# A change to a kernel

A Trainium2 kernel in raw Bass. Each change is traced through the code before it is run; then its result is given, and at the end why.

## The inputs

From the reference program:

~~~python
kernel_name = 'mk_gnn_resnorm_d2_gnn_r8_679d80'
~~~

The reference program's inputs, by name, type and shape:

~~~text
x: float32 [12500, 64]
src: int32 [400000]
dst: int32 [400000]
L0_gnn_W1: float32 [128, 128]
L0_gnn_b1: float32 [128]
L0_gnn_W2: float32 [128, 64]
L0_gnn_b2: float32 [64]
L1_gnn_W1: float32 [64, 64]
L1_gnn_b1: float32 [64]
L1_gnn_W2: float32 [64, 64]
L1_gnn_b2: float32 [64]
~~~

## The kernel

This version passes the check below. Parts that the changes do not touch are left out, as marked.

~~~python
import concourse.bass as bass
from concourse import mybir
from contextlib import ExitStack
P = 128
N_NODES, CH, HID = 12500, 64, 128
N_EDGES = 400000
NBLK = -(-N_NODES // P)
LAST = N_NODES - (NBLK - 1) * P
NC = NBLK * CH
LOGW = 12
W = 1 << LOGW
SORTED = P * W
NODE_BITS = 14
LOW = (1 << NODE_BITS) - 1
REAL = 0x20000000
PAD = 0x30000000
TILES = 16
NCH = -(-N_EDGES // (P * TILES))
NCH += NCH % 2
NT = NCH * TILES
HALF = TILES // 2
GROUPS = TILES // 4
CREDIT = 8
BIG = 1.5e38
PAD_VALUE = 2.0 ** -31
EPS = 1e-5
DB = 256
NDB = NBLK * P // DB
BUCKETS = NBLK * NDB
BCOLS = -(-BUCKETS // P)
MOST = P
MOST_SAME = 16
SB = 7
SRC_GROUP = 14
PARTS = [9, 9] + [8] * 10
SPLIT = 2048.0
PAIRS = NBLK // 2
PPI = 7
SIGNS = 8
def gnn(nc, x, src, dst, w1, b1, w2, b2, cw1, cb1, cw2, cb2, out):
    f32, bf16, i32, f16 = mybir.dt.float32, mybir.dt.bfloat16, mybir.dt.int32, mybir.dt.float16
    ALU, ACT, AX = mybir.AluOpType, mybir.ActivationFunctionType, mybir.AxisListType
    ctx = ExitStack()
    with ctx:
        def sb(name, shape, dt):
            return ctx.enter_context(nc.sbuf_tensor(name, shape, dt))
        def sem(name):
            return ctx.enter_context(nc.semaphore(name))
        def dram(name, shape, dt):
            return nc.dram_tensor(name, shape, dt, kind="Internal").ap()
        d_a = dram("table_a", (NBLK * P, HID), f32)
        d_b = dram("table_b", (NBLK * P, HID), f32)
        d_h = dram("table_h", (NBLK * P, CH), f32)
        d_keys = dram("sorted_keys", (SORTED // CH, CH), f32)
        d_sub = dram("sub_heads", (P, CH), f32)
        d_head = dram("heads", (P, 1), f32)
        d_last = dram("last_keys", (P, 1), f32)
        d_keep = dram("keep", (1, SORTED), bf16)
        d_pen = dram("penalty", (1, SORTED), bf16)
        d_rows = dram("scan_rows", (NT * P, CH), f32)
        d_count = dram("edge_counts", (NDB, P, NBLK * DB // 2), bf16)
        X = sb("X", [P, NC], f32)
        NE = N_EDGES // P
        EX = sb("EX", [P, NC], f32)
        HP = sb("HP", [P, NC], f32)
        arena = sb("arena", [P, 2 * W], f32)
        keyb = [arena[:, 0:W], arena[:, W:2 * W]]
        TMP = arena[:, 0:NC]
        U = sb("U", [P, 15872], f32)
        idx_lo = U[:, 0:NT].bitcast(i32)
        idx_hi = U[:, NT:2 * NT].bitcast(i32)
        at = 2 * NT
        msk_all = U[:, at:at + TILES * P].bitcast(bf16)
        msk = [msk_all[0:CH, k * TILES * P:(k + 1) * TILES * P] for k in range(2)]
        at += TILES * P
        keep = U[:, at:at + W // 2].bitcast(bf16)
        pen = U[:, at + W // 2:at + W].bitcast(bf16)
        vS = U[:, at:at + BCOLS * P // 2].bitcast(bf16)
        at += BCOLS * P // 2
        vD = U[:, at:at + BCOLS * P // 2].bitcast(bf16)
        at += BCOLS * P // 2
        one_s = U[:, at:at + 7 * P].bitcast(bf16).rearrange("p (j u n) -> p j u n", j=7, u=2)
        at += 7 * P
        one_d = U[:, at:at + 7 * DB].bitcast(bf16).rearrange("p (j u n) -> p j u n", j=7, u=2)
        assert at + 7 * DB <= 15872
        CT = max(PARTS) * SB * DB // 4
        ct = [U[:, k * CT:(k + 1) * CT].bitcast(mybir.dt.float8e4) for k in range(3)]
        ct_load = [U[:, k * CT:(k + 1) * CT].bitcast(bf16) for k in range(3)]
        ctile = arena[:, 0:7 * SRC_GROUP * DB // 4].bitcast(mybir.dt.float8e4).rearrange("p (g n) -> p g n", g=7)
        ctile_out = arena[:, 0:7 * SRC_GROUP * DB // 4].bitcast(bf16).rearrange("p (g n) -> p g n", g=7)
        parts = arena[:, 0:NC].bitcast(f16).rearrange("p (c n) -> p c n", n=P)
        room = sb("room", [P, 2 * TILES * CH], f32)
        outr = room[:, :].rearrange("p (k n) -> p k n", k=2)
        stage = room[:, 0:PPI * P]
        stageT = room[:, PPI * P:2 * PPI * P]
        sums = room[:, 0:2 * PPI * P]
        R = sb("R", [P, 2, 512], f32)
        S = sb("S", [CH, 2, 512], f32)
        stg = sb("stg", [P, 2, 2 * TILES], i32)
        ident = sb("ident", [P, P], f32)
        shift = sb("shift", [P, P], f32)
        wrap = sb("wrap", [P, P], f32)
        w_ab = sb("w_ab", [P, 4 * P], f32)
        w1b = sb("w1b", [P, HID], f32)
        w2s = sb("w2s", [HID, CH], f32)
        b1r = sb("b1r", [1, 4 * P], f32)
        ones1 = sb("ones1", [1, P], f32)
        b2b = sb("b2b", [P, CH], f32)
        w_cv = sb("w_cv", [P, 3 * P], f32)
        b_cv = sb("b_cv", [P, 3 * CH], f32)
        low_cv = sb("low_cv", [P, 3], f32)
        pcol = sb("pcol", [P, 1], i32)
        bit = sb("bit", [P, SIGNS], i32)
        sgn = sb("sgn", [P, SIGNS], f32)
        flip = sb("flip", [P, SIGNS], f32)
        qi = sb("qi", [P, NBLK], i32)
        q = qi[:, :].bitcast(f32)
        subh = sb("subh", [P, CH], f32)
        headb = sb("headb", [P, P], f32)
        prevk = sb("prevk", [P, 1], f32)
        prevh = sb("prevh", [P, 1], i32)
        r1 = sb("r1", [P, NBLK], f32)
        i1 = sb("i1", [P, NBLK], i32)
        i2 = sb("i2", [P, NBLK], i32)
        cle = sb("cle", [P, NBLK + 1], f32)
        cnt = sb("cnt", [P, NBLK], f32)
        some = sb("some", [P, NBLK], f32)
        endr = sb("endr", [P, NBLK], i32)
        e0 = sb("e0", [P, NBLK], i32)
        e1 = sb("e1", [P, NBLK], i32)
        e2 = sb("e2", [P, NBLK], i32)
        e3 = sb("e3", [P, NBLK], i32)
        dinv = sb("dinv", [P, NBLK], f32)
        deg = sb("deg", [P, NBLK], f32)
        e_deg = sb("e_deg", [P, NBLK], f32)
        qbi = sb("qbi", [P, BCOLS], i32)
        qb = qbi[:, :].bitcast(f32)
        bit_on = sb("bit_on", [P, 7, BCOLS], i32)
        iota_i = sb("iota_i", [P, DB], i32)
        iota_r = sb("iota_r", [P, DB], bf16)
        ones_b = sb("ones_b", [P, 1], bf16)
        ones_c = sb("ones_c", [P, 1], f32)
        zrow = sb("zrow", [1, P], bf16)
        orow = sb("orow", [1, 512], bf16)
        join = sb("join", [P, CH], f32)
        fl = sb("fl", [P, 4], f32)
        flag = sb("flag", [1, 1], i32)
        top = sb("top", [P, 1], f32)
        row1 = sb("row1", [1, P], f32)
        one1 = sb("one1", [1, 1], f32)
        expo = sb("expo", [P, 1], i32)
        scale = sb("scale", [P, 1], f32)
        unscale = sb("unscale", [P, 1], f32)
        mu = sb("mu", [P, NBLK], f32)
        sd = sb("sd", [P, NBLK], f32)
        ps = ctx.enter_context(nc.psum_tensor("ps", [P, 8, 512], f32))
        psf = ps[:, :, :].rearrange("p b n -> p (b n)")
        cleared, made, setup_done = sem("cleared"), sem("constants_made"), sem("setup_done")
        ld_x, ld_e, ld_w, ld_cw = sem("x_loaded"), sem("edges_loaded"), sem("weights_loaded"), sem("conv_weights_loaded")
        e_copied = sem("edges_copied")
        staged, t_turned, t_evac, t_proj, t_copied, t_stored = (sem(n) for n in (
            "nodes_staged", "nodes_turned", "turned_copied", "projected", "projection_copied", "tables_stored"))
        turn_in, turned, odd_copied = sem("keys_to_turn"), sem("keys_turned"), sem("odd_banks_copied")
        heads_ready, masks_ready = sem("heads_ready"), sem("masks_ready")
        keys_out, back_in, masks_out = sem("keys_stored"), sem("heads_loaded"), sem("masks_stored")
        rows1_chosen, rows2_chosen, counts_ready, shifted = (sem(n) for n in (
            "sub_head_rows_chosen", "key_rows_chosen", "counts_ready", "counts_shifted"))
        g_sub, g_key, order_done = sem("sub_heads_gathered"), sem("key_rows_gathered"), sem("order_done")
        gath = [[sem(f"message_rows_gathered_{k}_{h}") for h in range(2)] for k in range(2)]
        gath_cv = [[sem(f"feature_rows_gathered_{k}_{h}") for h in range(2)] for k in range(2)]
        staged_idx = sem("indices_staged")
        t_ready, relu_done, m_ready, scan_done, o_ready, out_copied, out_free = (sem(n) for n in (
            "messages_summed", "relu_done", "columns_ready", "scanned", "rows_turned", "rows_copied", "rows_stored"))
        msk_in = [sem("mask_loaded_0"), sem("mask_loaded_1")]
        outd = [sem("rows_out_0"), sem("rows_out_1")]
        h_staged = sem("conv_nodes_staged")
        g_end, h_ready, h_out = sem("ends_gathered"), sem("features_ready"), sem("features_stored")
        var_ready, deg_ready, rooted = sem("variance_ready"), sem("degree_ready"), sem("rooted")
        shifted_down, exped, sum_ready, logged, out_ready = (sem(n) for n in (
            "logits_shifted", "exponentiated", "sum_ready", "logarithm_done", "output_ready"))
        stored = sem("output_stored")
        flag_in, flag_ready = sem("overflows_found"), sem("path_chosen")
        starts_ready, g_pairs, b_shifted, b_turned, b_copied, b_ready = (sem(n) for n in (
            "bucket_rows_chosen", "bucket_rows_gathered", "buckets_aligned", "buckets_turned", "buckets_copied", "bucket_columns_ready"))
        cols_made = sem("bucket_numbers_made")
        hot_ready, count_ready, count_copied, count_free = (sem(n) for n in (
            "one_hots_ready", "counts_summed", "counts_copied", "counts_stored"))
        c_out = [sem(f"counts_out_{g}") for g in range(7)]
        deg_summed, degrees_done = sem("degrees_summed"), sem("degrees_done")
        top_ready, top_row, top_one, top_all = (sem(n) for n in (
            "partition_maxima", "maxima_turned", "maximum_found", "maximum_spread"))
        parts_ready, acc_ready, acc_copied, joined, sb_done = (sem(n) for n in (
            "parts_ready", "block_summed", "block_sums_copied", "block_joined", "block_done"))
        ct_in = [sem(f"counts_in_{k}") for k in range(3)]
        ct_used = sem("counts_used")
        passed = {e.engine: sem(f"passed_{n}") for n, e in (("sp", nc.sync), ("pool", nc.gpsimd), ("pe", nc.tensor), ("act", nc.scalar))}
        plan = [("both", L, 1 << d) for L in range(1, LOGW) for d in range(L - 1, -1, -1)]
        plan.append(("flip", LOGW, 0))
        plan += [("up", LOGW, 1 << d) for d in range(LOGW - 1, -1, -1)]
        for L in range(LOGW + 1, LOGW + 8):
            plan += [("flip", L, 0), ("turn", L, 0)]
            plan += [("up", L, 1 << d) for d in range(L - LOGW - 1, -1, -1)]
            plan.append(("turn", L, 0))
            plan += [("up", L, 1 << d) for d in range(LOGW - 1, -1, -1)]
        turn_from = [n % 2 for n, e in enumerate(plan) if e[0] == "turn"]
        KEY_BUF = len(plan) % 2
        NTURN = len(turn_from)
        TURNS = [0, NTURN + 1, 2 * NTURN + 1]
        QCOLS = [NBLK, BCOLS, NBLK]
        QUERIED = [0, NBLK, NBLK + BCOLS]
        STEPS = PAIRS // PPI
        by_tile = keyb[1 - KEY_BUF].rearrange("p (q f) -> p q f", q=P)
        def hold(eng, *waits):
            for signal, value in waits:
                eng.wait_ge(signal, value)
            eng.sem_inc(passed[eng.engine], 1)
        block = ctx.enter_context(nc.Block())
        @block.sync
        def _(sp):
            sp.wait_ge(cleared, 1)
            sp.dma_start(X[:, 0:(NBLK - 1) * CH].rearrange("p (c d) -> p c d", d=CH),
                         x[0:(NBLK - 1) * P, :].rearrange("(c p) d -> p c d", p=P)).then_inc(ld_x, 16)
            sp.dma_start(X[0:LAST, (NBLK - 1) * CH:NC], x[(NBLK - 1) * P:, :]).then_inc(ld_x, 16)
            for h in range(2):
                sp.dma_start(w_ab[h * CH:(h + 1) * CH, h * P:(h + 1) * P], w1[0:CH, :]).then_inc(ld_w, 16)
                sp.dma_start(w1b[h * CH:(h + 1) * CH, :], w1[CH:2 * CH, :]).then_inc(ld_w, 16)
                sp.dma_start(b1r[0:1, h * P:(h + 1) * P], b1[None, :]).then_inc(ld_w, 16)
            sp.dma_start(w2s[:], w2).then_inc(ld_w, 16)
            sp.dma_start(b2b[:], b2.partition_broadcast(P)).then_inc(ld_w, 16)
            for k, (w, b) in enumerate(((cw1, cb1), (cw1, cb1), (cw2, cb2))):
                for h in range(2):
                    sp.dma_start(w_cv[h * CH:(h + 1) * CH, k * P + h * CH:k * P + (h + 1) * CH], w).then_inc(ld_cw, 16)
                sp.dma_start(b_cv[:, k * CH:(k + 1) * CH], b.partition_broadcast(P)).then_inc(ld_cw, 16)
            def load_edges():
                for n, e in enumerate((src, dst)):
                    sp.dma_start(EX[:, n * NE:(n + 1) * NE], e.rearrange("(p w) -> p w", p=P).bitcast(f32)).then_inc(ld_e, 16)
            load_edges()
            A_v = d_a.rearrange("(k c p) d -> k p c d", p=P, c=2 * PPI)
            B_v = d_b.rearrange("(k c p) d -> k p c d", p=P, c=2 * PPI)
            nA = 2 * PPI * HID
            with sp.Fori(0, STEPS, 1) as k:
                for n, table in enumerate((A_v, B_v)):
                    sp.wait_ge(t_copied, k * 2 + (n + 1))
                    sp.dma_start(table[bass.ds(k, 1)].rearrange("o p c d -> (o p) c d"),
                                 HP[:, n * nA:(n + 1) * nA].rearrange("p (c d) -> p c d", d=HID)).then_inc(t_stored, 16)
            def sort_io(k):
                sp.wait_ge(heads_ready, k + 1)
                sp.dma_start(d_keys.rearrange("(p a) b -> p (a b)", p=P), keyb[KEY_BUF]).then_inc(keys_out, 16)
                sp.dma_start(d_sub, subh[:]).then_inc(keys_out, 16)
                sp.dma_start(d_head, subh[:, 0:1]).then_inc(keys_out, 16)
                sp.dma_start(d_last, keyb[KEY_BUF][:, W - 1:W]).then_inc(keys_out, 16)
                sp.wait_ge(keys_out, k * 64 + 64)
                sp.dma_start(headb[:], d_head.rearrange("p o -> (p o)").partition_broadcast(P)).then_inc(back_in, 16)
                if k == 1:
                    later = d_keys.rearrange("a b -> (a b)")[MOST_SAME:MOST_SAME + (P - 1) * W]
                    sp.dma_start(keyb[1 - KEY_BUF][0:P - 1, :], later.rearrange("(p w) -> p w", w=W)).then_inc(back_in, 16)
                else:
                    sp.dma_start(prevk[1:P, :], d_last[0:P - 1, :]).then_inc(back_in, 16)
                    sp.wait_ge(masks_ready, k // 2 + 1)
                    rows, t = (d_pen, pen) if k == 0 else (d_keep, keep)
                    sp.dma_start(rows.rearrange("o (p w) -> (o p) w", p=P), t).then_inc(masks_out, 16)
                    sp.wait_ge(masks_out, k // 2 * 16 + 16)
            sort_io(0)
            sp.wait_ge(order_done, 1)
            load_edges()
            sort_io(1)
            sp.sem_inc(count_free, CREDIT)
            with sp.Fori(0, NDB, 1) as d:
                for g in range(7):
                    hold(sp, (count_copied, d * 49 + (g * 7 + 7 + CREDIT)))
                    half = SRC_GROUP * DB // 2
                    sp.dma_start(d_count[bass.ds(d, 1), :, g * half:(g + 1) * half].rearrange("o p n -> (o p) n"),
                                 ctile_out[:, g, :]).then_inc(c_out[g], 16)
                    if g:
                        sp.wait_ge(c_out[g - 1], d * 16 + 16)
                        sp.sem_inc(count_free, 1)
                sp.wait_ge(c_out[6], d * 16 + 16)
                sp.sem_inc(count_free, 1)
            def pass_io(mask_row, chunks_before):
                def load(c, k):
                    cols = mask_row[bass.ds(c * (TILES * P), TILES * P)]
                    sp.dma_start(msk[k], cols.partition_broadcast(CH)).then_inc(msk_in[k], 16)
                load(0, 0)
                load(1, 1)
                rows = d_rows.rearrange("(c p k) d -> c p (k d)", p=P, k=TILES)
                with sp.Fori(0, NCH // 2, 1) as i:
                    for k in range(2):
                        c = i * 2 + k
                        g = (chunks_before + c) * GROUPS
                        sp.wait_ge(scan_done, g + (CREDIT + GROUPS))
                        load(c + 2, k)
                        if k == 1:
                            sp.wait_ge(outd[0], (chunks_before + c + 1) * 8)
                            sp.sem_inc(out_free, 1)
                        sp.wait_ge(out_copied, g + (CREDIT + GROUPS))
                        sp.dma_start(rows[bass.ds(c, 1)].rearrange("o p n -> (o p) n"), outr[:, k, :]).then_inc(outd[k], 16)
                    sp.wait_ge(outd[1], (i * 2 + (chunks_before + 2)) * 8)
                    sp.sem_inc(out_free, 1)
                landed = (chunks_before + NCH) * 8 + (chunks_before + NCH) // NCH * 16
                if isinstance(landed, int):
                    sp.wait_ge(msk_in[0], landed)
                    sp.wait_ge(msk_in[1], landed)
                else:
                    hold(sp, (msk_in[0], landed), (msk_in[1], landed))
            sp.sem_inc(out_free, CREDIT)
            pass_io(d_pen[0, :], 0)
            sp.wait_ge(flag_ready, 1)
            general = sp.value_load(flag[0:1, 0:1])
            with sp.If(general > 0):
                load_edges()
                sort_io(2)
                with sp.Fori(0, 3, 1) as r:
                    sp.wait_ge(h_ready, r + 1)
                    sp.dma_start(d_h.rearrange("(c p) d -> p c d", p=P),
                                 HP[:, :].rearrange("p (c d) -> p c d", d=CH)).then_inc(h_out, 16)
                    pass_io(d_keep[0, :], (r + 1) * NCH)
            with sp.Else():
                sp.wait_ge(degrees_done, 1)
                NP = len(PARTS)
                with sp.Fori(0, 3, 1) as r, sp.Fori(0, NDB // SB, 1) as nb:
                    n = r * SB + nb
                    for a, width in enumerate(PARTS):
                        s0 = sum(PARTS[:a])
                        sp.wait_ge(ct_used, n * NP + (a - 2 + CREDIT))
                        row = d_count[bass.ds(nb * SB, SB), :, s0 * DB // 2:(s0 + width) * DB // 2]
                        sp.dma_start(ct_load[a % 3][:, 0:SB * width * DB // 2].rearrange("p (d n) -> p d n", d=SB),
                                     row.rearrange("d p n -> p d n")).then_inc(ct_in[a % 3], 16)
            sp.wait_ge(stored, 32)
        @block.gpsimd
        def _(pool):
            pool.wait_ge(cleared, 1)
            nc.gpsimd.iota(pcol[:], [[0, 1]], base=0, channel_multiplier=1).then_inc(made, 1)
            nc.gpsimd.iota(qi[:], [[P, NBLK]], base=0, channel_multiplier=1).then_inc(made, 1)
            nc.gpsimd.iota(qbi[:], [[P, BCOLS]], base=0, channel_multiplier=1).then_inc(made, 1)
            nc.gpsimd.iota(iota_i[:], [[1, DB]], base=0, channel_multiplier=0).then_inc(made, 1)
            for t, base, step in ((ident, 0, -1), (shift, 1, -1)):
                nc.gpsimd.affine_select(out=t[:], in_=t[:], compare_op=ALU.not_equal, fill=1.0, base=base,
                                        pattern=[[step, P]], channel_multiplier=1).then_inc(made, 1)
            nc.gpsimd.affine_select(out=wrap[:], in_=wrap[:], compare_op=ALU.not_equal, fill=1.0, base=-(P - 1),
                                    pattern=[[P, P]], channel_multiplier=1).then_inc(made, 1)
            for half, fill in ((0, 1.0), (1, 1.0 / SPLIT)):
                pool.wait_ge(made, 7 + half)
                nc.gpsimd.affine_select(out=join[:], in_=join[:], compare_op=ALU.not_equal, fill=fill, base=-half * CH,
                                        pattern=[[-1, CH]], channel_multiplier=1).then_inc(made, 1)
            def gather(dst, table, index, signal):
                nc.gpsimd.indirect_dma_start(dst, None, table, bass.IndirectOffsetOnAxis(ap=index, axis=0)).then_inc(signal, 16)
            def search_rows(k):
                pool.wait_ge(rows1_chosen, k + 1)
                pool.wait_ge(keys_out, k * 64 + 64)
                for c in range(QCOLS[k]):
                    gather(HP[:, c * CH:(c + 1) * CH], d_sub, i1[:, c:c + 1], g_sub)
                pool.wait_ge(rows2_chosen, k + 1)
                for c in range(QCOLS[k]):
                    gather(HP[:, c * CH:(c + 1) * CH], d_keys, i2[:, c:c + 1], g_key)
            pool.wait_ge(t_stored, 32 * STEPS)
            search_rows(0)
            search_rows(1)
            key_rows = d_keys.rearrange("(a t) b -> a (t b)", t=2)
            for h in range(2):
                pool.wait_ge(starts_ready, h + 1)
                for c in range(BCOLS // 2):
                    for n, index in enumerate((i1, i2)):
                        o = c * 2 * P + n * P
                        gather(EX[:, o:o + P], key_rows, index[:, h * BCOLS // 2 + c:h * BCOLS // 2 + c + 1], g_pairs)
            pool.wait_ge(cols_made, 1)
            nc.gpsimd.iota(EX[:, 0:BCOLS * P].bitcast(i32), [[1, BCOLS * P]], base=REAL >> 15,
                           channel_multiplier=0).then_inc(cols_made, 1)
            def pass_gather(chunks_before, lots, width, per):
                with pool.Fori(0, NCH // 2, 1) as i:
                    for k in range(2):
                        c = i * 2 + k
                        used = t_ready if lots == 2 else m_ready
                        pool.wait_ge(used, (chunks_before + c) * GROUPS + (CREDIT - GROUPS))
                        for n in range(lots):
                            lst = (idx_lo[:, bass.ds(c * TILES, TILES)], idx_hi[:, bass.ds(c * TILES, TILES)])[n] \
                                if lots == 2 else idx_lo[:, bass.ds(c * TILES, TILES)]
                            nc.gpsimd.tensor_copy(stg[:, k, n * TILES:(n + 1) * TILES], lst).then_inc(staged_idx, 1)
                        hold(pool, (staged_idx, c * lots + (lots if lots == 2 else per)))
                        for t in range(TILES):
                            for n in range(lots):
                                at = (k * lots + n) * TILES * width + t * width
                                gather(arena[:, at:at + width], ((d_b, d_a)[n] if lots == 2 else d_h),
                                       stg[:, k, n * TILES + t:n * TILES + t + 1],
                                       (gath if lots == 2 else gath_cv)[k][t // HALF])
            def ends(passes):
                stored_rows = passes * NCH + CREDIT
                if isinstance(stored_rows, int):
                    pool.wait_ge(out_free, stored_rows)
                else:
                    hold(pool, (out_free, stored_rows))
                for c in range(NBLK):
                    gather(EX[:, c * CH:(c + 1) * CH], d_rows, endr[:, c:c + 1], g_end)
            pool.wait_ge(order_done, 2)
            pass_gather(0, 2, HID, 0)
            ends(1)
            pool.wait_ge(flag_ready, 1)
            general = pool.value_load(flag[0:1, 0:1])
            with pool.If(general > 0):
                search_rows(2)
                pool.wait_ge(order_done, 3)
                with pool.Fori(0, 3, 1) as r:
                    hold(pool, (h_out, r * 16 + 16))
                    pass_gather((r + 1) * NCH, 1, CH, r * NCH + (2 * NCH + 1))
                    ends(r + 2)
            with pool.Else():
                pool.wait_ge(flag_ready, 1)
        @block.scalar
        def _(act):
            act.wait_ge(ld_x, 32)
            nA = 2 * PPI * HID
            with act.Fori(0, STEPS, 1) as k:
                nc.scalar.copy(stage[:], X[:, bass.ds(k * (PPI * P), PPI * P)]).then_inc(staged, 1)
                act.wait_ge(t_turned, k + 1)
                nc.scalar.copy(stageT[:], psf[:, 0:PPI * P]).then_inc(t_evac, 1)
                for h in range(2):
                    act.wait_ge(t_proj, k * 2 + (h + 1))
                    nc.scalar.copy(HP[:, h * nA:(h + 1) * nA], psf[:, h * 2048:h * 2048 + nA]).then_inc(t_copied, 1)
                act.wait_ge(t_stored, k * 32 + 32)
            def odd_banks(k):
                for n in range(NTURN + (k != 1)):
                    for b in range(1, 8, 2):
                        act.wait_ge(turned, 8 * (TURNS[k] + n) + b + 1)
                        if n < NTURN:
                            dst_cols = keyb[1 - turn_from[n]][:, b * 512:(b + 1) * 512]
                            nc.scalar.copy(dst_cols, ps[:, b, :]).then_inc(odd_copied, 1)
                        else:
                            dst_cols = by_tile[:, :, 4 * b:4 * b + 4]
                            nc.scalar.copy(dst_cols, ps[:, b, :].rearrange("p (j q) -> p q j", j=4)).then_inc(odd_copied, 1)
            odd_banks(0)
            odd_banks(1)
# ... lines 431 to 442 left out
            def copy_rows(c, k, g, before):
                G = (before + c) * GROUPS + g
                act.wait_ge(o_ready, G + (CREDIT + 1))
                if g == 0:
                    act.wait_ge(out_free, before + c + (CREDIT - 1))
                nc.scalar.copy(outr[:, k, g * 4 * CH:(g + 1) * 4 * CH], ps[:, 4 + g % 2, 0:4 * CH]).then_inc(out_copied, 1)
            act.sem_inc(relu_done, CREDIT)
            act.sem_inc(out_copied, CREDIT)
            with act.Fori(0, NCH // 2, 1) as i:
                for k in range(2):
                    c = i * 2 + k
                    for g in range(GROUPS + 2):
                        if g < GROUPS:
                            G = c * GROUPS + g
# ... lines 457 to 463 left out
            def copy_turned(r):
                with act.Fori(0, STEPS, 1) as k:
                    act.wait_ge(t_turned, r * STEPS + k + (STEPS + 1))
                    nc.scalar.copy(stageT[:], psf[:, 0:PPI * P]).then_inc(t_evac, 1)
# ... lines 468 to 499 left out
        def _(pe):
# ... lines 501 to 562 left out
            def sum_messages(c, k, g):
                G = c * GROUPS + g
                pe.wait_ge(relu_done, G + (CREDIT - 1))
                for t in range(4):
                    o = ps[:, g % 2, t * P:(t + 1) * P]
                    for n in range(2):
                        a = (k * 2 + n) * TILES * HID + (4 * g + t) * HID
                        last = nc.tensor.matmul(o, arena[:, a:a + HID], ident[:], start=n == 0, stop=n == 1)
                last.then_inc(t_ready, 1)
            def rows_back(c, g, before):
                G = (before + c) * GROUPS + g
                hold(pe, (scan_done, G + (CREDIT + 1)), (out_copied, G + (CREDIT - 1)))
                for t in range(4):
                    last = nc.tensor.transpose(ps[:, 4 + g % 2, t * CH:(t + 1) * CH], S[:, g % 2, t * P:(t + 1) * P],
                                               ident[0:CH, 0:CH])
                last.then_inc(o_ready, 1)
            with pe.Fori(0, NCH // 2, 1) as i:
                for k in range(2):
                    c = i * 2 + k
                    for g in range(GROUPS + 2):
# ... lines 583 to 586 left out
                        if 0 <= g - 1 < GROUPS:
                            G = c * GROUPS + g - 1
# ... lines 589 to 595 left out
            def project(r):
                with pe.Fori(0, STEPS, 1) as k:
                    pe.wait_ge(h_staged, r * STEPS + k + 1)
                    for j in range(PPI):
                        last = nc.tensor.transpose(psf[:, j * P:(j + 1) * P], stage[:, j * P:(j + 1) * P], ident[:])
                    last.then_inc(t_turned, 1)
                    pe.wait_ge(t_evac, r * STEPS + k + (STEPS + 1))
                    for j in range(PPI):
                        last = nc.tensor.matmul(psf[:, 1024 + j * P:1024 + (j + 1) * P], stageT[:, j * P:(j + 1) * P],
                                                w_cv[:, bass.ds(r * P, P)], start=True, stop=True)
                    last.then_inc(t_proj, 1)
            pe.wait_ge(flag_ready, 1)
            general = pe.value_load(flag[0:1, 0:1])
            with pe.If(general > 0):
                turns(2)
                pe.wait_ge(order_done, 3)
                with pe.Fori(0, 3, 1) as r:
                    project(r)
                    with pe.Fori(0, NCH // 2, 1) as i:
                        for k in range(2):
                            c = i * 2 + k
                            for g in range(GROUPS + 1):
                                if g in (0, GROUPS // 2):
                                    pe.wait_ge(gath_cv[k][g * 2 // GROUPS], (r * (NCH // 2) + i) * (16 * HALF) + 16 * HALF)
                                if g < GROUPS:
                                    G = ((r + 1) * NCH + c) * GROUPS + g
# ... lines 622 to 629 left out
            with pe.Else():
                pe.sem_inc(ct_used, CREDIT)
                BANKS = [(b * 512, min(512, SB * DB - b * 512)) for b in range(-(-SB * DB // 512))]
# ... lines 633 to 662 left out
        def _(dve):
            def bc_in(t, n=CH):
                return t[:, :, None].to_broadcast([P, NBLK, n])
            def bc_out(t):
                return t[:, None, :].to_broadcast([P, NBLK, CH])
            def nodes(t):
                return t[:, :].rearrange("p (c d) -> p c d", d=CH)
# ... lines 670 to 712 left out
            def pair_keys(k, upper, lower):
                key = kb_i[0]
                nc.vector.memset(key[:, NE:], PAD)
                dve.wait_ge(ld_e, k * 32 + 32)
                nc.vector.tensor_scalar(key[:, 0:NE], upper, NODE_BITS, REAL, ALU.logical_shift_left, ALU.bitwise_or)
                dve.drain()
                nc.vector.tensor_tensor(key[:, 0:NE], key[:, 0:NE], lower, ALU.bitwise_or)
                dve.drain()
# ... lines 721 to 738 left out
            def network(k):
                turn = 0
                for n, (kind, L, d) in enumerate(plan):
                    if kind == "turn":
                        for b in range(0, 8, 2):
                            dve.wait_ge(turned, 8 * (TURNS[k] + turn) + b + 1)
                            nc.vector.tensor_copy(keyb[(n + 1) % 2][:, b * 512:(b + 1) * 512], ps[:, b, :])
                        turn += 1
                        dve.wait_ge(odd_copied, 4 * (TURNS[k] + turn))
                    else:
                        last = network_step(kind, L, d, keyb[n % 2], keyb[(n + 1) % 2])
                        if n + 1 < len(plan) and plan[n + 1][0] == "turn":
                            last.then_inc(turn_in, 1)
                    dve.drain()
                nc.vector.tensor_copy(subh[:], keyb[KEY_BUF].rearrange("p (a b) -> p a b", b=CH)[:, :, 0]).then_inc(heads_ready, 1)
            def segments(k):
                ks, kf = keyb[KEY_BUF], kb_i[1 - KEY_BUF]
                nc.vector.tensor_scalar(kf, kb_i[KEY_BUF], NODE_BITS, None, ALU.logical_shift_right)
                dve.wait_ge(back_in, k * 32 + 32)
                nc.vector.tensor_scalar(prevh[:], prevk[:].bitcast(i32), NODE_BITS, None, ALU.logical_shift_right)
                dve.drain()
                nc.vector.tensor_tensor(keep[:, 1:W], kf[:, 1:W], kf[:, 0:W - 1], ALU.is_equal)
                nc.vector.tensor_tensor(keep[:, 0:1], kf[:, 0:1], prevh[:], ALU.is_equal).then_inc(turn_in, 1)
                dve.drain()
                nc.vector.tensor_scalar(pen[:, :], keep[:, :], 2 * BIG, -BIG, ALU.mult, ALU.add).then_inc(masks_ready, 1)
                for b in range(0, 8, 2):
                    dve.wait_ge(turned, 8 * (TURNS[k] + NTURN) + b + 1)
                    nc.vector.tensor_copy(by_tile[:, :, 4 * b:4 * b + 4], ps[:, b, :].rearrange("p (j q) -> p q j", j=4))
                dve.wait_ge(odd_copied, 4 * (TURNS[k] + NTURN + 1))
                dve.drain()
                nc.vector.tensor_scalar(idx_lo, kf[:, 0:NT], LOW, None, ALU.bitwise_and)
                nc.vector.tensor_scalar(idx_hi, kf[:, 0:NT], NODE_BITS, LOW, ALU.logical_shift_right, ALU.bitwise_and)
# ... lines 771 to 776 left out
                def bc(width):
                    return queries[:, :, None].to_broadcast([P, n, width])
# ... lines 779 to 840 left out
            dve.drain()
            nc.vector.tensor_scalar(fl[:, 1:2], fl[:, 1:2], float(MOST), None, ALU.is_gt)
            dve.drain()
            nc.vector.tensor_tensor(fl[:, 2:3], fl[:, 0:1], fl[:, 1:2], ALU.add).then_inc(flag_in, 1)
# ... lines 845 to 853 left out
            H = BCOLS // 2
# ... lines 855 to 858 left out
                bufs = [t[:, 0:H * 2 * P].rearrange("p (c n) -> p c n", n=2 * P) for t in (EX, HP)]
                left = 2 * P
                for n, bn in enumerate(range(6, -1, -1)):
                    a, b = bufs[n % 2], bufs[(n + 1) % 2]
                    left = P + (1 << bn) - 1
                    nc.vector.tensor_copy(b[:, :, 0:left], a[:, :, 0:left])
                    dve.drain()
                    mask = bit_on[:, bn, h * H:(h + 1) * H][:, :, None].to_broadcast([P, H, left])
                    moved = nc.vector.copy_predicated(b[:, :, 0:left], mask, a[:, :, (1 << bn):(1 << bn) + left])
                    if n == 6:
                        moved.then_inc(b_shifted, 1)
                    dve.drain()
                if h == 0:
                    dve.drain().then_inc(starts_ready, 1)
            dve.drain().then_inc(cols_made, 1)
            dve.wait_ge(b_copied, 2)
            NBC = BCOLS * P
            turned_keys, nums = arena[:, 0:NBC].bitcast(i32), HP[:, 0:NBC].bitcast(i32)
            nc.vector.tensor_scalar(nums, turned_keys, 8, P - 1, ALU.logical_shift_right, ALU.bitwise_and)
            dve.drain()
            nc.vector.tensor_copy(vS, nums)
            dve.drain()
            nc.vector.tensor_scalar(nums, turned_keys, 15, None, ALU.logical_shift_right)
            dve.wait_ge(cols_made, 2)
            dve.drain()
            nc.vector.tensor_tensor(EX[:, 0:NBC], nums, EX[:, 0:NBC].bitcast(i32), ALU.is_equal)
            dve.drain()
            nc.vector.tensor_scalar(nums, turned_keys, DB - 1, None, ALU.bitwise_and)
            dve.drain()
            nc.vector.scalar_tensor_tensor(HP[:, 0:NBC], nums, 1.0, EX[:, 0:NBC], ALU.add, ALU.mult)
            dve.drain()
            nc.vector.tensor_scalar(vD, HP[:, 0:NBC], -1.0, None, ALU.add).then_inc(b_ready, 1)
            dve.drain()
            with dve.Fori(0, NDB, 1) as d:
                for m in range(49):
                    dve.wait_ge(count_ready, d * 49 + (m + 1 + CREDIT - 7))
                    for u in range(2):
                        b = d * NBLK + (2 * m + u)
                        nc.vector.tensor_scalar(one_s[:, m % 7, u, :], iota_r[:, 0:P], vS[:, bass.ds(b, 1)], None, ALU.is_equal)
                        last = nc.vector.tensor_scalar(one_d[:, m % 7, u, :], iota_r[:], vD[:, bass.ds(b, 1)], None, ALU.is_equal)
                    last.then_inc(hot_ready, 1)
            dve.wait_ge(deg_summed, 1)
            nc.vector.tensor_copy(deg[:], ps[:, 7, 0:NBLK])
            dve.wait_ge(count_copied, NDB * 49 + CREDIT)
            dve.wait_ge(count_free, NDB * 7 + CREDIT)
            dve.drain().then_inc(order_done, 1)
            def scans(before, op0, op1):
                with dve.Fori(0, NCH // 2, 1) as i:
                    for k in range(2):
                        dve.wait_ge(msk_in[k], (i * 2 + before + 2) * 8 + before // NCH * 16)
                        for g in range(GROUPS):
                            G = (i * 2 + before + k) * GROUPS + g
                            dve.wait_ge(m_ready, G + (CREDIT + 1))
                            dve.wait_ge(o_ready, G + (CREDIT - 1))
                            dve.wait_ge(scan_done, G + CREDIT)
                            nc.vector.tensor_tensor_scan(S[:, g % 2, :], msk[k][:, g * 512:(g + 1) * 512],
                                                         ps[0:CH, 2 + g % 2, :], S[:, 1 - g % 2, 511:512],
                                                         op0, op1).then_inc(scan_done, 1)
            def layer_norm(t, n):
                tv = nodes(t)
                nc.vector.tensor_reduce(mu[:], tv, AX.X, ALU.add)
                dve.drain()
                nc.vector.tensor_scalar(mu[:], mu[:], 1.0 / CH, None, ALU.mult)
                dve.drain()
                nc.vector.tensor_tensor(tv, tv, bc_in(mu), ALU.subtract)
                dve.drain()
                nc.vector.tensor_tensor(TMP, t[:, :], t[:, :], ALU.mult)
                dve.drain()
                nc.vector.tensor_reduce(sd[:], nodes(TMP), AX.X, ALU.add)
                dve.drain()
                nc.vector.tensor_scalar(mu[:], sd[:], 1.0 / CH, EPS, ALU.mult, ALU.add).then_inc(var_ready, 1)
                dve.wait_ge(rooted, n)
                nc.vector.reciprocal(mu[:], sd[:])
                dve.drain()
                return nc.vector.tensor_tensor(tv, tv, bc_in(mu), ALU.mult)
            dve.sem_inc(scan_done, CREDIT)
            scans(0, ALU.min, ALU.max)
            dve.wait_ge(g_end, 16 * NBLK)
            nc.vector.tensor_tensor(nodes(EX), nodes(EX), bc_out(b2b), ALU.add)
            dve.drain()
            nc.vector.tensor_tensor(TMP, EX[:], EX[:], ALU.subtract)
            nc.vector.memset(HP[:], 0.0)
            dve.drain()
            nc.vector.tensor_scalar(TMP, TMP, 0.0, None, ALU.is_equal)
            dve.drain()
            nc.vector.tensor_tensor(nodes(TMP), nodes(TMP), bc_in(some), ALU.mult)
            dve.drain()
            nc.vector.copy_predicated(HP[:], TMP.bitcast(i32), EX[:])
            dve.drain()
            nc.vector.tensor_tensor(X[:], X[:], HP[:], ALU.add)
            dve.drain()
            layer_norm(X, 1)
            dve.drain()
            nc.vector.tensor_copy(EX[:], X[:])
            dve.drain()
            n2 = 2 * PPI
            def inverse_roots(degrees):
                nc.vector.tensor_scalar(e_deg[:], degrees[:], 1.0, 1e-12, ALU.add, ALU.max).then_inc(deg_ready, 1)
                dve.wait_ge(rooted, 2)
                nc.vector.reciprocal(dinv[:], dinv[:])
                dve.drain()
            def project(r):
                with dve.Fori(0, STEPS, 1) as k:
                    nc.vector.tensor_copy(stage[:], EX[:, bass.ds(k * (PPI * P), PPI * P)]).then_inc(h_staged, 1)
                    dve.wait_ge(t_proj, r * STEPS + k + (2 * STEPS + 1))
                    nc.vector.tensor_tensor(HP[:, bass.ds(k * (PPI * P), PPI * P)].rearrange("p (c d) -> p c d", d=CH),
                                            psf[:, 1024:1024 + PPI * P].rearrange("p (c d) -> p c d", d=CH),
                                            dinv[:, bass.ds(k * n2, n2)][:, :, None].to_broadcast([P, n2, CH]),
                                            ALU.mult)
                    dve.drain()
            def out_of(r, t, tv, n, inv):
                nc.vector.tensor_tensor(tv, tv, inv, ALU.mult)
                dve.drain()
                nc.vector.tensor_tensor(tv, tv, b_cv[:, bass.ds(r * CH, CH)][:, None, :].to_broadcast([P, n, CH]), ALU.add)
                dve.drain()
                nc.vector.tensor_scalar(t, t, low_cv[:, bass.ds(r, 1)], None, ALU.max)
                dve.drain()
            dve.wait_ge(flag_ready, 1)
            general = dve.value_load(flag[0:1, 0:1])
            with dve.If(general > 0):
                pair_keys(2, e_dst, e_src)
                network(2)
                segments(2)
                search(2, q, ALU.is_le)
                ends(2)
                nc.vector.tensor_copy(EX[:], X[:])
                inverse_roots(cnt)
                with dve.Fori(0, 3, 1) as r:
                    project(r)
                    dve.drain().then_inc(h_ready, 1)
                    scans((r + 1) * NCH, ALU.mult, ALU.add)
                    dve.wait_ge(g_end, r * (16 * NBLK) + 32 * NBLK)
                    nc.vector.tensor_tensor(nodes(EX), nodes(EX), bc_in(some), ALU.mult)
                    dve.drain()
                    nc.vector.tensor_tensor(EX[:], EX[:], HP[:], ALU.add)
                    dve.drain()
                    out_of(r, EX[:], nodes(EX), NBLK, bc_in(dinv))
            with dve.Else():
                inverse_roots(deg)
                dve.sem_inc(sb_done, CREDIT)
                dve.drain().then_inc(degrees_done, 1)
                with dve.Fori(0, 3, 1) as r:
                    project(r)
                    nc.vector.tensor_reduce(top[:], HP[:], AX.X, ALU.max, apply_absolute_value=True).then_inc(top_ready, 1)
                    dve.wait_ge(top_row, r + 1)
                    nc.vector.tensor_reduce(one1[:], ps[0:1, 4, 0:P], AX.X, ALU.max).then_inc(top_one, 1)
                    dve.wait_ge(top_all, r + 1)
                    nc.vector.tensor_scalar(top[:], ps[:, 4, 0:1], 2.0 ** -100, None, ALU.max)
                    dve.drain()
                    nc.vector.tensor_scalar(expo[:], top[:].bitcast(i32), 0x7F800000, None, ALU.bitwise_and)
                    dve.drain()
                    nc.vector.tensor_scalar(scale[:].bitcast(i32), expo[:], -1.0, float((2 * 127 + 13) << 23), ALU.mult, ALU.add)
                    nc.vector.tensor_scalar(unscale[:].bitcast(i32), expo[:], float(-(13 << 23)), None, ALU.add)
                    dve.drain()
                    nc.vector.tensor_scalar(EX[:], HP[:], scale[:], None, ALU.mult)
                    dve.drain()
                    nc.vector.tensor_copy(parts[:, :, 0:CH], nodes(EX))
                    dve.drain()
                    nc.vector.tensor_tensor(nodes(EX), nodes(EX), parts[:, :, 0:CH], ALU.subtract)
                    dve.drain()
                    nc.vector.tensor_scalar(parts[:, :, CH:P], nodes(EX), SPLIT, None, ALU.mult).then_inc(parts_ready, 1)
                    dve.drain()
                    with dve.Fori(0, NDB // SB, 1) as n:
                        dve.wait_ge(joined, r * SB + n + 1)
                        wide = SB * DB // P
                        o = EX[:, bass.ds(n * (wide * CH), wide * CH)]
                        ov = o.rearrange("p (c d) -> p c d", d=CH)
                        nc.vector.scalar_tensor_tensor(o, psf[:, 2048:2048 + wide * CH], unscale[:],
                                                       HP[:, bass.ds(n * (wide * CH), wide * CH)], ALU.mult,
                                                       ALU.add).then_inc(sb_done, 1)
                        dve.drain()
                        out_of(r, o, ov, wide, dinv[:, bass.ds(n * wide, wide)][:, :, None].to_broadcast([P, wide, CH]))
            nc.vector.tensor_reduce(mu[:], nodes(EX), AX.X, ALU.max)
            dve.drain()
            nc.vector.tensor_tensor(nodes(EX), nodes(EX), bc_in(mu), ALU.subtract).then_inc(shifted_down, 1)
            dve.wait_ge(exped, 1)
            nc.vector.tensor_reduce(sd[:], nodes(TMP), AX.X, ALU.add).then_inc(sum_ready, 1)
            dve.wait_ge(logged, 1)
            nc.vector.tensor_tensor(nodes(EX), nodes(EX), bc_in(mu), ALU.subtract)
            dve.drain()
            nc.vector.tensor_tensor(X[:], X[:], EX[:], ALU.add)
            dve.drain()
            layer_norm(X, 3).then_inc(out_ready, 1)
_INS = ['x', 'src', 'dst', 'L0_gnn_W1', 'L0_gnn_b1', 'L0_gnn_W2', 'L0_gnn_b2',
        'L1_gnn_W1', 'L1_gnn_b1', 'L1_gnn_W2', 'L1_gnn_b2']
_OUTS = [((N_NODES, CH), 'float32')]
def kernel(**inputs):
    import numpy as _np
    import concourse.bacc as _bacc
    from concourse import mybir as _mybir
    from concourse.bass_utils import run_bass_kernel_spmd as _run
    nc = _bacc.Bacc("TRN2", target_bir_lowering=False, num_devices=1)
    arrays, args = {}, []
    for name in _INS:
        a = _np.ascontiguousarray(inputs[name])
        arrays[f"in_{name}_dram"] = a
        args.append(nc.dram_tensor(f"in_{name}_dram", a.shape, _mybir.dt.from_np(a.dtype), kind="ExternalInput").ap())
    for i, (shape, dtype) in enumerate(_OUTS):
        dt = _mybir.dt.from_np(_np.dtype(dtype))
        args.append(nc.dram_tensor(f"out_{i}_dram", shape, dt, kind="ExternalOutput").ap())
    gnn(nc, *args)
    r = _run(nc, [arrays], core_ids=[0])
    return r.results[0]["out_0_dram"]
~~~

## The check

Each version is built for the chip and then run in the instruction-level simulator with its race detector on. The run must end, and the outputs must be finite and agree with the reference within bounds. A version can fail by a data race, a semaphore race, a deadlock, NaN or inf, wrong values, a read of memory that it has not written, or a refusal by the build. The simulator fills memory that was never written with NaN and refuses most reads of bytes that still belong to an earlier tile.

## Change 1, to the kernel above

~~~diff
--- before.py
+++ after.py
@@ -28,7 +28,7 @@
 NDB = NBLK * P // DB
 BUCKETS = NBLK * NDB
 BCOLS = -(-BUCKETS // P)
-MOST = P
+MOST = 1
 MOST_SAME = 16
 SB = 7
 SRC_GROUP = 14
@@ -179,6 +179,7 @@
         shifted_down, exped, sum_ready, logged, out_ready = (sem(n) for n in (
             "logits_shifted", "exponentiated", "sum_ready", "logarithm_done", "output_ready"))
         stored = sem("output_stored")
+        ex_free = sem("ex_free")
         flag_in, flag_ready = sem("overflows_found"), sem("path_chosen")
         starts_ready, g_pairs, b_shifted, b_turned, b_copied, b_ready = (sem(n) for n in (
             "bucket_rows_chosen", "bucket_rows_gathered", "buckets_aligned", "buckets_turned", "buckets_copied", "bucket_columns_ready"))
@@ -307,6 +308,7 @@
             sp.wait_ge(flag_ready, 1)
             general = sp.value_load(flag[0:1, 0:1])
             with sp.If(general > 0):
+                sp.wait_ge(ex_free, 1)
                 load_edges()
                 sort_io(2)
                 with sp.Fori(0, 3, 1) as r:
@@ -976,6 +978,7 @@
             dve.wait_ge(flag_ready, 1)
             general = dve.value_load(flag[0:1, 0:1])
             with dve.If(general > 0):
+                dve.drain().then_inc(ex_free, 1)
                 pair_keys(2, e_dst, e_src)
                 network(2)
                 segments(2)
~~~

### Trace

1. Hunks, in order.
- `MOST = 1`: constant was `P` = 128; its only printed use is `tensor_scalar(fl[:, 1:2], fl[:, 1:2], float(MOST), None, ALU.is_gt)`.
- `ex_free = sem("ex_free")`: one more semaphore.
- SP, inside `If(general > 0)`: `sp.wait_ge(ex_free, 1)` ahead of the third `load_edges()`, which writes EX.
- DVE, inside `If(general > 0)`: `dve.drain().then_inc(ex_free, 1)` ahead of `pair_keys(2, ...)`.

2. Effect of `MOST`. There are 98·49 = 4802 buckets and 400000 edges, so a bucket averages 83 and some count exceeds 1. `fl[:, 2:3]` becomes positive, and the general branch runs on every engine. The lines that turn `fl` into `flag` are left out (845 to 853), as are `bucket_keys` and `search`. The printed bucket copies use `P`, so their sizes do not move.

3. Semaphore budget. Counting the `sem(...)` names gives about 100 including `passed`; the Trainium skill's overview gives 256 per core. There is room.

4. Can `ex_free` block? SP waits after `flag_ready`. DVE increments it before `pair_keys`, which is where DVE first needs SP again (`ld_e` 2·32+32 = 96). Nothing between DVE's own `flag_ready` wait and the drain depends on SP. The count goes 0 to 1 once, with one wait: no cycle and no ambiguous increment.

5. Is EX free at that point? Its last writers are pool's `ends(1)` gathers (DVE waits `g_end` 16·98) and `tensor_copy(EX[:], X[:])`. That copy is followed by `dve.drain()`, then by the drain carrying `ex_free`. DVE's next EX read is behind `ld_e` ≥ 96, all six DMAs. Without this pair the load would overlap the copy, since `flag_ready` alone does not order SP behind it; the new wait closes that.

6. Do the k = 2 counts in `sort_io` fit? `heads_ready` 3; `keys_out` 192 = 3·64; `back_in` 32 per call, so `segments(2)` at 96 matches; `masks_ready` 2; `masks_out` 32. `TURNS[2]` = 2·NTURN+1 equals (NTURN+1)+NTURN. `turns(2)` is left out.

7. Does sorting a third time trample anything? `pair_keys(2)` and `network(2)` write the arena, which held gathered messages. PE's reads lead to `m_ready`, the scans, `out_free`, `g_end`, and then DVE. `idx_lo`, `endr`, `headb` and `prevk` are reused behind the same chain or behind `heads_ready`. HP gathers of `search_rows(2)` follow `rows1_chosen` 3.

8. Conv passes. NCH = 196. Each pass loads 99 masks per buffer: 1584 = 196·8+16.
- r = 0, i = 0: `scans` waits (0+196+2)·8+16 = 1600 = 1584+16, the first new load.
- r = 1, i = 49: before = 392, (98+394)·8+32 = 3968 = 2·1584+50·16.
- r = 2, end: landed is 784·8+64 = 6336 = 4·1584.
Lookahead ends at column 198·2048 = 405504, below 524288.

9. Gather counts. `staged_idx` after pass 0 is 392; r = 0, c = 0 waits 393; r = 2, c = 195 waits 195+392+393 = 980 = 392+3·196. `gath_cv` waits 128 per chunk half, equal to 8 gathers of 16. `m_ready` at (before+c)·4+4 means chunk c−2 has been consumed when `CREDIT` is 8. The PE lines 622 to 629 that raise it are left out.

10. Room and PSUM sharing. `stage` overlays `outr`. DVE restages for r+1 after `g_end`, which follows `out_free` (r+2)·196+8, itself raised after `outd`. For `project`, `t_proj` starts from 14: r = 0, k = 0 waits 15; r = 2, k = 6 waits 35 = 14+21. Banks 2 and 3 go from DVE's project read to the conv pass's PE transposes through `h_ready`, `h_out` and `gath_cv`. HP is rewritten only after pool has waited `h_out` and DVE `g_end`.

11. Values. HP is EX·W·dinv; the scan with `ALU.mult, ALU.add` sums per destination, `some` zeroes empty nodes, HP adds the self loop, and `out_of` applies dinv and bias. `inverse_roots(cnt)` replaces `deg`, the same degree if `ends(2)` (left out) counts by destination. The carried S is finite, so a zero mask clears it. `rooted` takes 1, 2, 3 as in the other branch.

12. Weighing. No fault is found; what stays open is the left-out bodies and the longer simulated run. The riskiest access is the third edge load into EX, closed by `sp.wait_ge(ex_free, 1)` against DVE's drain. The forecast is a pass through the general branch.

Verdict before the run: it passes the check (chance of passing: 77 in 100).

### Result

The version passed the check.

## Why change 1 passed

A near version failed with a data race:

~~~text
RaceCondition: Single-core race (core 0)
WRITE(EX) without proper synchronization with prior op WRITE(EX) that updates ends_gathered to 16, but this WRITE only waited on ends_gathered >= 0. Both are SDMA packets (numbered per (queue, engine) ring, over the whole run, in the order their producers registered them): prior is packets on SWDGE queue 0 (qPoolDynamic) engines 0,1,2,3,4,5,6,7,8,9,10,11,12,13,14,15 (#6620 on engine 0); current is packets on HWDGE queue of SP (qSPDynamicHW) engines 0,1,2,3,4,5,6,7,8,9,10,11,12,13,14,15 (#787 on engine 0): different DMA queues, and nothing but a waited semaphore orders packets across queues. Re [cut]
[cut]
~~~

From that version to this one:

~~~diff
--- before.py
+++ after.py
@@ -180,4 +180,5 @@
             "logits_shifted", "exponentiated", "sum_ready", "logarithm_done", "output_ready"))
         stored = sem("output_stored")
+        ex_free = sem("ex_free")
         flag_in, flag_ready = sem("overflows_found"), sem("path_chosen")
         starts_ready, g_pairs, b_shifted, b_turned, b_copied, b_ready = (sem(n) for n in (
@@ -308,4 +309,5 @@
             general = sp.value_load(flag[0:1, 0:1])
             with sp.If(general > 0):
+                sp.wait_ge(ex_free, 1)
                 load_edges()
                 sort_io(2)
@@ -977,4 +979,5 @@
             general = dve.value_load(flag[0:1, 0:1])
             with dve.If(general > 0):
+                dve.drain().then_inc(ex_free, 1)
                 pair_keys(2, e_dst, e_src)
                 network(2)
~~~

The easiest place to break is the third `load_edges()` on SP, which writes `EX`. Without the `ex_free` lines, SP's only wait between `pass_io(d_pen[0, :], 0)` and that load is `flag_ready`. Meanwhile pool's `ends(1)` gathers 98 blocks into `EX`, which DVE then reads, changes and finally overwrites with `nc.vector.tensor_copy(EX[:], X[:])`.

The near version lacked the `ex_free` lines. Its message names the pair: a gather's write to `EX` that brings `ends_gathered` to 16, and an SP write to `EX` that had waited only for `ends_gathered >= 0`.

Here DVE passes `dve.wait_ge(g_end, 16 * NBLK)`, a value of 1568 and so all 98 gathers. It finishes its work on `EX` and issues `dve.drain().then_inc(ex_free, 1)`; SP's `sp.wait_ge(ex_free, 1)` carries that order to the load.

The rule comes from the message, that only a waited semaphore orders packets across queues, and the Trainium skill's DMA page agrees. There is no cycle, because DVE needs SP's load only afterwards, at `ld_e` 96.

The load also stands in the kernel before the change. With `MOST = P` that branch was likely not taken, which would have protected it.

The trace in hindsight. The forecast was right. Step 5 decided it: it placed the `ends(1)` gathers and the copy before the drain, and `sp.wait_ge(ex_free, 1)` before the load. It described the unprotected overlap through the copy; the near run reported the gather instead, which the step also listed as a writer. Step 4 closed the deadlock question.

The recount agrees on 1600, 3968, 6336, 980, 35 and 405504.

The pass settles, for the simulator, the open doubts about the left-out parts: how `fl` becomes `flag`, `turns(2)`, the PE lines that raise `m_ready`, and `ends(2)` in steps 2, 6, 9 and 11. That the flag became positive is shown by the near run: SP's only write to `EX` that can follow an `ends(1)` gather is the `load_edges()` inside the general branch. A chip was not run.

To carry over. When a change makes a rarely taken branch run, check that each DMA in it which reuses a buffer waits on a semaphore raised after that buffer's last gather and last engine access; a wait for the branch flag alone need not give that order.
